# A change to a kernel

A Trainium2 kernel in raw Bass. Each change is traced through the code before it is run; then its result is given, and at the end why.

## The inputs

From the reference program:

~~~python
kernel_name = 'mk_gnn_resnorm_d1_gnn_r8_658456'
_drawn_inputs = setup_inputs
def setup_inputs(seed: int=0):
    np.random.seed(seed)
    _w = jnp.asarray
    def _rec_inputs():
        import jax
        import jax.numpy as jnp
        _gk = jax.random.key(seed)
        x = -0.0005121 + 1.001 * jax.random.normal(jax.random.fold_in(_gk, 1), (12500, 64), jnp.float32)
        src = jax.random.randint(jax.random.fold_in(_gk, 2), (400000,), 0, 12500, jnp.int32)
        dst = jnp.minimum((12500 * jax.random.uniform(jax.random.fold_in(_gk, 3), (400000,)) ** 2.0).astype(jnp.int32), 99999)
        _o = jnp.argsort(dst, stable=True)
        src = src[_o]
        dst = dst[_o]
        edge_attr_64 = -9.77346e-05 + 0.999888 * jax.random.normal(jax.random.fold_in(_gk, 12), (400000, 64), jnp.float32)
        return (x, src, dst, edge_attr_64)
    x, src, dst, edge_attr_64 = _rec_inputs()
    def _L0_gnn_setup():
        import jax, jax.numpy as jnp
        import numpy as np
        N_NODES = 6250
        N_EDGES = 100000
        NDIM_IN = 64
        EDIM = 64
        NDIM_OUT = 64
        key = jax.random.key(seed)
        ks = jax.random.split(key, 8)
        def xav(k, shape):
            fan_in, fan_out = (shape[0], shape[-1])
            std = np.sqrt(2.0) * np.sqrt(2.0 / (fan_in + fan_out))
            return jax.random.normal(k, shape, dtype=jnp.float32) * std
        return {'nfeats': jax.random.normal(ks[0], (N_NODES, NDIM_IN), dtype=jnp.float32), 'efeats': jax.random.normal(ks[1], (N_EDGES, EDIM), dtype=jnp.float32), 'W_ne': xav(ks[2], (NDIM_IN + EDIM, NDIM_OUT)), 'W_attn': xav(ks[3], (2 * NDIM_IN + EDIM, 1)), 'b_attn': jnp.zeros((1,), dtype=jnp.float32), 'W_out': xav(ks[4], (NDIM_IN + NDIM_OUT, NDIM_OUT)), 'src': jax.random.randint(ks[5], (N_EDGES,), 0, N_NODES, dtype=jnp.int64 if jax.config.jax_enable_x64 else jnp.int32), 'dst': jax.random.randint(ks[6], (N_EDGES,), 0, N_NODES, dtype=jnp.int64 if jax.config.jax_enable_x64 else jnp.int32)}
    _L0_gnn_all = _L0_gnn_setup()
    _L0_gnn_in = {k: v for k, v in _L0_gnn_all.items() if k in ('W_ne', 'W_attn', 'b_attn', 'W_out')}
    del _L0_gnn_all
    return {'x': x, 'src': src, 'dst': dst, 'edge_attr_64': edge_attr_64, 'L0_gnn_W_ne': _L0_gnn_in['W_ne'], 'L0_gnn_W_attn': _L0_gnn_in['W_attn'], 'L0_gnn_b_attn': _L0_gnn_in['b_attn'], 'L0_gnn_W_out': _L0_gnn_in['W_out']}
def setup_inputs(seed=0):
    import zlib
    import numpy as np
    out = dict(_drawn_inputs(seed))
    spreads = {}
    factors = {}
    for name, (base, spread) in spreads.items():
        noise = np.random.default_rng([zlib.crc32(name.encode()), seed]).standard_normal(out[name].shape)
        drawn = base * np.exp(spread * noise) if base else spread * noise
        out[name] = jnp.asarray(drawn.astype(out[name].dtype))
    for name, factor in factors.items():
        out[name] = (out[name] * factor).astype(out[name].dtype)
    return out
~~~

## The kernel

This version passes the check below. Parts that the changes do not touch are left out, as marked.

~~~python
from contextlib import ExitStack
import concourse.bass as bass
from concourse import mybir
F32 = mybir.dt.float32
I32 = mybir.dt.int32
U32 = mybir.dt.uint32
ALU = mybir.AluOpType
ACT = mybir.ActivationFunctionType
AX = mybir.AxisListType.X
AXY = mybir.AxisListType.XY
P = 128
J = 8
ST = P * J
RING = 10
LAG = 2
LEAD = 3
AHEAD = 3
F = 64
# ... lines 19 to 23 left out
AW = 2 * XW
SLOPE = 0.01
EPS = 1e-5
FAR = 2.0 ** 48
UNSEEN = 1e24
# ... lines 29 to 34 stand in the diff
    NL = N - (NB - 1) * P
    NT = -(-E // ST)
    JL = (E - (NT - 1) * ST) // P
    TURNS = (NT - 1) // RING
# ... lines 39 to 48 stand in the diff
    with ctx:
        def sb(name, shape, dt=F32):
            return ctx.enter_context(nc.sbuf_tensor(name, shape, dt))
        def ps(name, shape, dt=F32):
            return ctx.enter_context(nc.psum_tensor(name, shape, dt))
        def sem(name):
            return ctx.enter_context(nc.semaphore(name))
# ... lines 56 to 58 left out
        ident = sb("ident", [P, P])
        pcol_i = sb("pcol_i", [P, 1], I32)
        pcol = sb("pcol", [P, 1])
        wcol_i = sb("wcol_i", [P, NB + 1], I32)
        wshift = sb("wshift", [P, NB + 1])
# ... lines 64 to 71 left out
        wz = sb("wz", [P, F])
        xt = sb("xt", [P, NB, F])
        y1 = sb("y1", [P, NB + 2, F])
        y0 = y1[:, 2:NB + 2, :]
        acc = sb("acc", [P, (NB + 1) * AW])
        accv = acc[:, :].rearrange("p (b f) -> p b f", f=AW)
# ... lines 78 to 84 left out
        ubc = sb("ubc", [P, 2, ST])
        dnone = sb("dnone", [P, ST - JL * P], I32)
        trip = sb("trip", [1, TC * P * 2], I32)
        lowf = sb("lowf", [P, NT, 2])
        nidbias = sb("nidbias", [P, NT])
        half = sb("half", [P, NT, 2])
# ... lines 91 to 95 left out
        prod = sb("prod", [P, J * 2 * F])
        u = sb("u", [P, 2, J])
        um = sb("um", [P, ST])
        e1 = sb("e1", [P, ST])
        zb = sb("zb", [P, ST])
        zT = dbc[:, :, :].bitcast(F32)
        pT = sb("pT", [P, 2, 512])
        nbias = sb("nbias", [P, 1])
# ... lines 104 to 106 left out
        cmax = sb("cmax", [P, 1])
        nn = sb("nn", [P, 1])
# ... lines 109 to 118 stand in the diff
        psS = ps("psS", [P, ST])
        psT = ps("psT", [P, 2, 512])
        psG = ps("psG", [P, 512])
        psM = ps("psM", [P, 512])
# ... lines 123 to 128 stand in the diff
        dt_in = sem("dt_in")
        d_in = [sem(f"d_in{r}") for r in range(2)]
# ... lines 131 to 138 left out
        out_done = sem("out_done")
# ... lines 140 to 153 left out
        y_ready = sem("y_ready")
        y_copied = sem("y_copied")
# ... lines 156 to 164 left out
        prod_done = sem("prod_done")
        cmax_done = sem("cmax_done")
        nbias_done = sem("nbias_done")
# ... lines 168 to 170 left out
        added = sem("added")
        rescaled = sem("rescaled")
# ... lines 173 to 200 stand in the diff
        @block.sync
        def _(sp):
            full = NT - 1
            def load_src(t, s):
                sp.dma_start(srcs[:, s, :], edge_rows(src, t).rearrange("(p j) -> p j", j=J).bitcast(U32)).then_inc(idx_in[s], 16)
            def load_ef(t, s):
                sp.dma_start(Ve[:, s, :, :], (ef[bass.ds(t * ST, ST), :]).rearrange("(p j) f -> p j f", j=J)).then_inc(ef_in[s], 16)
            def load_dst(t, r):
                sp.dma_start(dbc[:, r, :], edge_rows(dst, t).rearrange("(a e) -> a e", a=1).broadcast_to((P, ST))).then_inc(d_in[r], 16)
            def store_scores(n, r):
                sp.wait_ge(u_done, n + 1)
                sp.dma_start(scores[r, :].rearrange("(p j) -> p j", j=J), u[:, r, :]).then_inc(u_out, 16)
            def spread_scores(n, r):
                sp.wait_ge(u_out, 16 * n + 16)
# ... lines 215 to 247 left out
            def step(k, s):
                t, n, r = RING * k + s, RING * k + (s - RING + LEAD), (s + LEAD) % 2
                store_scores(n, r)
                load_dst(n, r)
                spread_scores(n, r)
                if not isinstance(k, int) or s + AHEAD < RING:
                    ahead = (s + AHEAD) % RING
                    sp.wait_ge(h_in[ahead], 16 * J * (k + (1 if s + AHEAD >= RING else 0)))
                    load_src(t + AHEAD, ahead)
                sp.wait_ge(v_free[s], freed(s, k))
                load_ef(t, s)
# ... lines 259 to 277 stand in the diff
            sp.wait_ge(u_done, full + 1)
            sp.dma_start(scores[full % 2, 0:JL * P].rearrange("(p j) -> p j", j=JL), u[:, full % 2, 0:JL]).then_inc(u_out, 16)
            sp.wait_ge(dnone_set, 1)
# ... lines 281 to 297 stand in the diff
            nc.gpsimd.memset(ident[:, :], 0.0).then_inc(pool_step, 1)
            step += 1
            pool.wait_ge(pool_step, step)
# ... lines 301 to 304 left out
            nc.gpsimd.iota(wcol_i[:, :], pattern=[[1, NB + 1]], base=0, channel_multiplier=0).then_inc(consts, 1)
            def gather(s, n):
                for j in range(n):
                    nc.gpsimd.indirect_dma_start(Vx[:, s, j, 1:XW], None, x[:, :],
                                                 bass.IndirectOffsetOnAxis(ap=srcs[:, s, j:j + 1], axis=0)).then_inc(h_in[s], 16)
# ... lines 310 to 329 left out
        def _(act):
# ... lines 331 to 337 left out
            for c, (b, n) in enumerate(chunks):
                last = b + n == NB
# ... lines 340 to 360 left out
            def x_pair(n):
                nc.scalar.copy(xs[:, :], xt[:, bass.ds(2 * n, 2), :].rearrange("p b f -> p (b f)")).then_inc(xs_ready, 1)
            act.sem_inc(y_copied, 1)
            g = act.alloc_register("g_act")
            coming = [act.alloc_register(f"coming_count_act{i}") for i in range(RING)]
            act.reg_mov(g, 1)
            def weights_out(i):
                act.wait_ge(turned, g)
                nc.scalar.copy(pT[:, i, :], psT[:, i, :]).then_inc(pt[i], 1)
            def supertile(k, s, ahead):
                t = RING * k + s
                windows = act.snap(coming[s], min_val=1, max_val=NB)
                if ahead:
                    act.wait_ge(d_in[s % 2], 16 * (RING // 2 * k + s // 2) + 16)
                else:
# ... lines 376 to 386 stand in the diff
                    nc.scalar.activation(psE[:, :], um[:, :], ACT.Exp, bias=ebias[:, 1:2], scale=SLOPE)
# ... lines 388 to 393 stand in the diff
            act.wait_ge(trip_in, 16)
            act.wait_ge(node_set, 1)
            with act.Fori(0, YT) as k:
# ... lines 397 to 402 left out
                        y_pair(YS * k + s)
            with act.Fori(YT, TURNS) as k:
# ... lines 405 to 443 stand in the diff
            def step(ins):
                steps[0] += 1
                ins.then_inc(dve_step, 1)
                dve.wait_ge(dve_step, steps[0])
            nc.vector.memset(wo_xx[:, :], 0.0).then_inc(wo_cleared, 1)
            nc.vector.memset(xt[:, NB - 1, :], 0.0).then_inc(xpad, 1)
# ... lines 450 to 455 left out
            nc.vector.memset(slopes[:, 0:1], -1.0)
            nc.vector.memset(slopes[:, 1:2], -SLOPE)
# ... lines 458 to 463 stand in the diff
                step(nc.vector.tensor_tensor(prod[:, 0:n * F].rearrange("p (b f) -> p b f", f=F), xt[:, b:b + n, 0:F],
                                             wa[:, w * F:(w + 1) * F].unsqueeze(1).broadcast_to((P, n, F)), ALU.mult))
                return nc.vector.tensor_reduce(dest, prod[:, 0:n * F].rearrange("p (b f) -> p b f", f=F), AX, ALU.add)
# ... lines 467 to 491 left out
            def edge_product(s):
                for k, rows in enumerate((Vx[:, s, :, 1:XW], Ve[:, s, :, :])):
                    last = nc.vector.tensor_tensor(prod[:, k * J * F:(k + 1) * J * F].rearrange("p (j f) -> p j f", f=F), rows,
# ... lines 495 to 499 left out
            for s in range(2):
                dve.wait_ge(ef_in[s], 16)
                dve.wait_ge(h_in[s], 16 * J)
# ... lines 503 to 505 left out
            nc.vector.memset(acc[:, 0:TC * ST], 0.0).then_inc(acc_cleared, 1)
# ... lines 507 to 509 left out
            step(nc.vector.tensor_scalar(wshift[:, :], wshift[:, :], -P * FAR, None, ALU.mult))
            dve.wait_ge(lowf_in, 16)
            step(nc.vector.tensor_scalar(half[:, :, 1], lowf[:, :, 1], pcol[:, 0:1], None, ALU.is_gt))
# ... lines 513 to 518 stand in the diff
            nc.vector.memset(psE[:, :], 0.0)
            step(nc.vector.memset(zb[:, :], 0.0))
            step(nc.vector.memset(psT[:, :, :], 0.0))
            dve.sem_inc(turned, 1)
# ... lines 523 to 528 stand in the diff
            g = dve.alloc_register("g_dve")
            tile_of = [dve.alloc_register(f"t_{i}_before") for i in range(LAG + 1)]
            block_of = [dve.alloc_register(f"b_{i}_before") for i in range(LAG + 1)]
            scored = dve.alloc_register("scored")
            produced = dve.alloc_register("produced")
            coming_block = [dve.alloc_register(f"coming_block{i}") for i in range(RING)]
            coming_count = [dve.alloc_register(f"coming_count{i}") for i in range(RING)]
# ... lines 536 to 546 left out
            def share_out(tb):
                dve.wait_ge(turned, g)
                nc.vector.tensor_tensor(shares, psG[:, 0:AW].unsqueeze(1).broadcast_to((P, 2, AW)),
                                        half[:, bass.ds(tb, 1), :].rearrange("p a k -> p (a k)").unsqueeze(2).broadcast_to((P, 2, AW)), ALU.mult).then_inc(merged, 1)
            def merge(bb):
                dve.wait_ge(merged, g)
                nc.vector.tensor_tensor(accv[:, bass.ds(bb, 2), :], accv[:, bass.ds(bb, 2), :], shares, ALU.add).then_inc(added, 1)
            def rescale(bb):
                dve.wait_ge(added, g)
                nc.vector.tensor_tensor(accv[:, bass.ds(bb, 2), :], accv[:, bass.ds(bb, 2), :], alpha[:, :].unsqueeze(2).broadcast_to((P, 2, AW)), ALU.mult).then_inc(rescaled, 1)
            def pass_on():
                for i in range(LAG, 0, -1):
                    dve.reg_mov(tile_of[i], tile_of[i - 1])
# ... lines 560 to 566 stand in the diff
                dve.reg_mov(block_of[0], coming_block[s])
                dve.reg_mov(tile_of[0], t)
                dve.reg_mov(scored, 16 * (RING // 2 * k + s // 2) + 16)
# ... lines 570 to 575 stand in the diff
                                            half[:, ts, :].rearrange("p a k -> p (a k)").unsqueeze(2).broadcast_to((P, 2, 3)), ALU.mult).then_inc(wn0, 1)
                    dve.wait_ge(wn0, g)
                    nc.vector.tensor_tensor(wnode[:, :], picked[:, 0, :], picked[:, 1, :], ALU.add)
                    dve.wait_ge(lowf_in, 16)
                    dve.wait_ge(u_in[r], scored)
                    dve.wait_ge(sq_done, g)
                    nc.vector.tensor_tensor_reduce(out=um[:, :], in0=ubc[:, r, :], in1=psS[:, :], scale=1.0, scalar=-3e38,
                                                   op0=ALU.subtract, op1=ALU.max, accum_out=cmax[:, :]).then_inc(cmax_done, 1)
                    dve.wait_ge(cmax_done, g)
                    nc.vector.scalar_tensor_tensor(bounds[:, :], slopes[:, :], cmax[:, 0:1], wnode[:, :], ALU.mult, ALU.add).then_inc(bounds_done, 1)
                    dve.wait_ge(bounds_done, g)
                    nc.vector.tensor_reduce(nn[:, :], bounds[:, :], AX, ALU.min).then_inc(nn_done, 1)
                    dve.wait_ge(nn_done, g)
                    nc.vector.scalar_tensor_tensor(node[:, bass.ds(b, 2), 2], keep[:, ts, :].rearrange("p a k -> p (a k)"), nn[:, 0:1], node[:, bass.ds(b, 2), 2],
                                                   ALU.add, ALU.min).then_inc(node_set, 1)
                    share_out(tb)
# ... lines 592 to 597 stand in the diff
                    if not isinstance(t, int):
                        dve.reg_mov(produced, t + 3)
                    dve.wait_ge(h_in[s2], 16 * J * k2 + 16 * (J if left != 2 else JL))
                    if y_steps is not None:
                        dve.wait_ge(y_ready, y_steps + 1)
                    edge_product(s2).then_inc(prod_done, 1)
                    dve.wait_ge(prod_done, done)
                    edge_score(r).then_inc(u_done, 1)
# ... lines 606 to 623 stand in the diff
            dve.wait_ge(alpha_done, g)
            share_out(tb)
# ... lines 626 to 628 left out
            b, tb, bb, bb1 = offsets()
            share_out(tb)
# ... lines 631 to 671 stand in the diff
            pe.wait_ge(w_in, 16 * 6)
            nc.tensor.transpose(psG[0:F, 0:P], wne[:, :], ident[:, :]).then_inc(wt_ready, 1)
# ... lines 674 to 679 left out
            def y_pair(n):
                pe.wait_ge(xs_ready, n + 1)
                pe.wait_ge(y_copied, n + 1)
                y_turn()
                y_multiply().then_inc(y_ready, 1)
            g = pe.alloc_register("g_pe")
            coming = [pe.alloc_register(f"coming_pe{i}") for i in range(RING)]
            pe.reg_mov(g, 2)
            pe.sem_inc(y_ready, 1)
            def turn(i, n):
                for j in range(4 * i, min(n, 4 * i + 4)):
                    last = nc.tensor.transpose(psT[:, i, (j - 4 * i) * P:(j - 4 * i + 1) * P],
                                               e1[:, 0:n * P].rearrange("q (p j) -> q j p", j=n)[:, j, :], ident[:, :])
                return last
            def multiply(i, s, n):
                for j in range(4 * i, min(n, 4 * i + 4)):
                    last = nc.tensor.matmul(psG[:, 0:AW], pT[:, i, (j - 4 * i) * P:(j - 4 * i + 1) * P],
# ... lines 697 to 701 left out
            def window(s, n):
# ... lines 703 to 706 left out
                pe.wait_ge(pt[0], g)
                multiply(0, s, n)
# ... lines 709 to 716 stand in the diff
            pe.wait_ge(trip_in, 16)
            with pe.Fori(0, YT) as k:
                counts(k)
                for s in range(RING):
                    if s < YS:
                        pe.wait_ge(prod_done, RING * k + s + 3)
                        y_pair(YS * k + s)
                    supertile(RING * k + s, s, True)
# ... lines 725 to 758 stand in the diff
    import numpy as _np
# ... lines 760 to 774 left out
~~~

## The check

Each version is built for the chip and then run in the instruction-level simulator with its race detector on. The run must end, and the outputs must be finite and agree with the reference within bounds. A version can fail by a data race, a semaphore race, a deadlock, NaN or inf, wrong values, a read of memory that it has not written, or a refusal by the build. The simulator fills memory that was never written with NaN and refuses most reads of bytes that still belong to an earlier tile.

## Change 1, to the kernel above

~~~diff
--- before.py
+++ after.py
@@ -29,6 +29,7 @@
 KEEP = 1e30
 TINY = 1e-30
 CB = 14
+BACK = 6
 def graph_attention(nc, x, src, dst, ef, w_ne, w_att, b_att, w_out, out):
     N, E = x.shape[0], src.shape[0]
     NB = -(-N // P)
@@ -39,10 +40,12 @@
     PAIRS = NB // 2
     YT = YS = 7
     TC = -(-NT // P)
-    OCT = NB // 8
-    NR = NB - 8 * OCT
+    EVENTS = (TURNS - YT) * RING // 2
+    LAST = NB - BACK
+    assert NT + 3 * EVENTS <= J * 2 * F
+    GROUP = RING // 2
     assert TURNS * RING == NT - 1 and JL * P + (NT - 1) * ST == E and 4 < JL < J
-    assert 0 < NR <= 4 and OCT >= 4 and OCT % 2 == 0 and E >= ST
+    assert E >= ST and 4 < BACK <= 8 and 0 < LAST and TURNS > YT + 2
     assert YT * YS == PAIRS and 2 * PAIRS == NB and YS <= RING and YT < TURNS - 1
     chunks = [(b, min(CB, NB - b)) for b in range(0, NB, CB)]
     ctx = ExitStack()
@@ -109,10 +112,25 @@
         ebias = sb("ebias", [P, 3])
         alpha = sb("alpha", [P, 2])
         picked = sb("picked", [P, 2, 3])
-        rl = sb("rl", [P, NB])
-        mean = sb("mean", [P, 8])
-        var = sb("var", [P, NB])
-        rstd = sb("rstd", [P, NB])
+        zs = sb("zs", [P, P])
+        zTs = sb("zTs", [P, P])
+        fl = sb("fl", [P, BACK])
+        fm = sb("fm", [P, BACK])
+        fv = sb("fv", [P, BACK])
+        fs = sb("fs", [P, BACK])
+        rs = sb("rs", [P, BACK])
+        ro = sb("ro", [P, GROUP, F])
+        fy = prod[:, 0:BACK * F]
+        fr = prod[:, BACK * F:2 * BACK * F]
+        fout = sb("fout", [P, GROUP, F])
+        nidlast = sb("nidlast", [P, 1])
+        firsts = prod[0:1, 0:NT]
+        ones = prod[0:1, NT:NT + EVENTS]
+        reach = prod[0:1, NT + EVENTS:NT + 2 * EVENTS]
+        final = prod[0:1, NT + 2 * EVENTS:NT + 3 * EVENTS]
+        fint = sb("fint", [1, EVENTS + GROUP + 1], I32)
+        ends_f = sb("ends_f", [1, 2])
+        ends = sb("ends", [1, 2], I32)
         raw = acc[:, :].bitcast(I32)
         dst_t = raw[:, 0:TC * ST].rearrange("p (c e) -> p c e", c=TC)
         psE = ps("psE", [P, ST])
@@ -123,6 +141,8 @@
         wa_v = psM[:, 0:2 * F].rearrange("p (k f) -> p k f", f=F)
         xT_y = psM[:, P:2 * P]
         y_out = psM[:, 2 * P:3 * P]
+        z_out = psM[:, P:P + F]
+        zT_ps = psM[:, 3 * P:4 * P]
         w_in = sem("w_in")
         x_in = [sem(f"x_in{c}") for c in range(len(chunks))]
         xr_in = sem("xr_in")
@@ -173,28 +193,33 @@
         alpha_done = sem("alpha_done")
         u_done = sem("u_done")
         all_merged = sem("all_merged")
-        rl_ready = sem("rl_ready")
-        h_ready = sem("h_ready")
+        table = sem("table")
+        zs_ready = sem("zs_ready")
         z_turned = sem("z_turned")
         z_copied = sem("z_copied")
-        o_ready = sem("o_ready")
-        o_read = sem("o_read")
-        cen_done = sem("cen_done")
-        relu_done = sem("relu_done")
-        sum_done = sem("sum_done")
-        sq_ready = sem("sq_ready")
-        sq_summed = sem("sq_summed")
-        var_done = sem("var_done")
+        z_done = sem("z_done")
+        fin_l = sem("fin_l")
+        fin_rl = sem("fin_rl")
+        fin_y = sem("fin_y")
+        fin_r = sem("fin_r")
+        fin_m = sem("fin_m")
+        fin_c = sem("fin_c")
+        fin_s = sem("fin_s")
+        fin_w = sem("fin_w")
+        fin_q = sem("fin_q")
         std_ready = sem("std_ready")
-        rstd_done = sem("rstd_done")
-        rows_ready = sem("rows_ready")
+        rs_ready = sem("rs_ready")
+        scaled = sem("scaled")
+        rows_out = [sem(f"rows_out{q}") for q in range(GROUP)]
+        late_out = sem("late_out")
+        back_turned = sem("back_turned")
+        back_copied = sem("back_copied")
+        back_done = sem("back_done")
+        back_var = sem("back_var")
+        back_std = sem("back_std")
+        back_rows = sem("back_rows")
         def freed(s, k):
             return k + (1 if s == RING - 1 else 0)
-        def width(o):
-            return 8 if not isinstance(o, int) or 0 <= o < OCT else NR if o == OCT else 0
-        def octets(octet, late):
-            for o in range(OCT + 1 + late):
-                octet(o, o % 2)
         block = ctx.enter_context(nc.Block())
         def edge_rows(dram, t):
             return dram[bass.ds(t * ST, ST)] if not isinstance(t, int) else dram[t * ST:(t + 1) * ST]
@@ -259,19 +284,42 @@
             for s in range(AHEAD):
                 sp.wait_ge(h_in[s], 16 * J)
                 load_src(RING + s, s)
-            with sp.Fori(1, TURNS - 1) as k:
+            blocks = [sp.alloc_register(f"block_sp{q}") for q in range(GROUP)]
+            def finished(k):
+                at = GROUP * (k - YT - 2)
+                sp.load(blocks, fint[0:1, bass.ds(at, GROUP)] if not isinstance(k, int) else fint[0:1, at:at + GROUP])
+            def store_rows(k, q):
+                m = k - YT - 2
+                at = sp.snap(blocks[q], min_val=0, max_val=NB - 3)
+                sp.wait_ge(rows_out[q - 1], 16 * (m + 3) if q else 16 * (m + 2))
+                sp.wait_ge(scaled, m + 2)
+                sp.dma_start(out[bass.ds(at * P, P), :], ro[:, q, :]).then_inc(rows_out[q], 16)
+            with sp.Fori(1, YT + 2) as k:
                 for s in range(RING):
                     step(k, s)
+            sp.wait_ge(table, 1)
+            with sp.Fori(YT + 2, TURNS - 1) as k:
+                finished(k)
+                for s in range(RING):
+                    step(k, s)
+                    if 0 < s <= GROUP:
+                        store_rows(k, s - 1)
+            finished(TURNS - 1)
             for s in range(RING):
                 if s == RING - AHEAD:
                     sp.wait_ge(h_in[0], 16 * J * TURNS)
                     sp.dma_start(srcs[:, 0, 0:JL], src[full * ST:E].rearrange("(p j) -> p j", j=JL).bitcast(U32)).then_inc(idx_in[0], 16)
                 step(TURNS - 1, s)
+                if 0 < s <= GROUP:
+                    store_rows(TURNS - 1, s - 1)
+            finished(TURNS)
             for s in range(RING - LEAD):
                 n = full - RING + LEAD + s
                 store_scores(n, n % 2)
                 load_dst(n, n % 2)
                 spread_scores(n, n % 2)
+                if 0 < s <= GROUP:
+                    store_rows(TURNS, s - 1)
                 if s == 0:
                     sp.wait_ge(v_free[0], TURNS)
                     sp.dma_start(Ve[:, 0, 0:JL, :], ef[full * ST:E, :].rearrange("(p j) f -> p j f", j=JL)).then_inc(ef_in[0], 16)
@@ -281,17 +329,15 @@
             sp.dma_start(dbc[:, full % 2, 0:JL * P], dst[full * ST:E].rearrange("(a e) -> a e", a=1).broadcast_to((P, JL * P))).then_inc(d_in[full % 2], 16)
             sp.dma_start(dbc[:, full % 2, JL * P:ST], dnone[:, :]).then_inc(d_in[full % 2], 16)
             spread_scores(full, full % 2)
-            for o in range(OCT):
-                sp.wait_ge(rows_ready, o + 1)
-                sp.dma_start(out[o * 8 * P:(o + 1) * 8 * P, :].rearrange("(b p) f -> p b f", p=P), y0[:, 8 * o:8 * o + 8, :]).then_inc(out_done, 16)
-            sp.wait_ge(rows_ready, OCT + 1)
-            n = NR - 1
-            outs = OCT + 1
-            if n:
-                sp.dma_start(out[8 * OCT * P:(NB - 1) * P, :].rearrange("(b p) f -> p b f", p=P), y0[:, 8 * OCT:NB - 1, :]).then_inc(out_done, 16)
-                outs += 1
+            finished(TURNS + 1)
+            for q in range(GROUP):
+                store_rows(TURNS + 1, q)
+            for q in range(GROUP):
+                sp.wait_ge(rows_out[q], 16 * (TURNS - YT) + 32)
+            sp.wait_ge(back_rows, 1)
+            sp.dma_start(out[LAST * P:(NB - 1) * P, :].rearrange("(b p) f -> p b f", p=P), y0[:, LAST:NB - 1, :]).then_inc(out_done, 16)
             sp.dma_start(out[(NB - 1) * P:N, :], y0[0:NL, NB - 1, :]).then_inc(out_done, 16)
-            sp.wait_ge(out_done, 16 * outs)
+            sp.wait_ge(out_done, 32)
         @block.gpsimd
         def _(pool):
             step = 0
@@ -376,11 +422,23 @@
                     act.wait_ge(d_in[s % 2], 16 * (t // 2) + 32)
                 with act.Fori(0, windows) as w:
                     act.wait_ge(lowf_in, 16)
-                    nc.scalar.activation(nbias[:, :], nidbias[:, bass.ds(t, 1)], ACT.Identity, bias=wshift[:, bass.ds(w, 1)]).then_inc(nbias_done, 1)
+                    if ahead:
+                        nc.scalar.activation(nbias[:, :], nidbias[:, bass.ds(t, 1)], ACT.Identity, bias=wshift[:, bass.ds(w, 1)]).then_inc(nbias_done, 1)
+                    else:
+                        here = act.snap(at_block, min_val=0, max_val=NB - 1)
+                        nc.scalar.activation(nbias[:, :], nidlast[:, :], ACT.Identity, bias=wshift[:, bass.ds(here, 1)]).then_inc(nbias_done, 1)
                     act.wait_ge(nbias_done, g)
                     nc.scalar.activation(psS[:, :], dbc[:, s % 2, :], ACT.Square, bias=nbias[:, 0:1], scale=FAR).then_inc(sq_done, 1)
                     weights_out(0)
                     weights_out(1)
+                    if not ahead:
+                        act.wait_ge(z_turned, late)
+                        nc.scalar.copy(zTs[:, :], zT_ps).then_inc(z_copied, 1)
+                        act.wait_ge(scaled, late_rows)
+                        rows = act.snap(of_block, min_val=0, max_val=NB - 3)
+                        act.dma_start(out[bass.ds(rows * P, P), :], ro[:, GROUP - 1, :]).then_inc(late_out, 16)
+                        act.reg_add(late_rows, late_rows, 1)
+                        act.reg_add(sent, sent, 16)
                     act.wait_ge(nn_done, g)
                     nc.scalar.activation(ebias[:, :], wnode[:, :], ACT.Identity, bias=nn[:, 0:1], scale=-1.0).then_inc(ebias_done, 1)
                     act.wait_ge(ebias_done, g)
@@ -388,6 +446,13 @@
                     nc.scalar.activation(zb[:, :], um[:, :], ACT.Exp, bias=ebias[:, 0:1]).then_inc(e_done, 1)
                     act.wait_ge(rescaled, g)
                     nc.scalar.activation(alpha[:, :], half[:, bass.ds(t, 1), :].rearrange("p a k -> p (a k)"), ACT.Exp, scale=ebias[:, 2:3]).then_inc(alpha_done, 1)
+                    if not ahead:
+                        act.reg_add(of_block, at_block, -BACK)
+                        act.reg_alu(of_block, of_block, 0, ALU.max)
+                        act.reg_add(at_block, at_block, 1)
+                        act.wait_ge(fin_q, late)
+                        nc.scalar.activation(fs[:, GROUP - 1:GROUP], fv[:, GROUP - 1:GROUP], ACT.Sqrt).then_inc(std_ready, 1)
+                        act.reg_add(late, late, 1)
                     act.reg_add(g, g, 1)
             def counts(k):
                 act.load(coming, trip[0:1, bass.ds(2 * RING * k, 2 * RING)].rearrange("a (t k) -> a t k", k=2)[:, :, 1])
@@ -405,39 +470,35 @@
                 counts(k)
                 for s in range(RING):
                     supertile(k, s, True)
+                    if s % 2:
+                        act.wait_ge(z_turned, GROUP * (k - YT) + s // 2 + 2)
+                        nc.scalar.copy(zTs[:, :], zT_ps).then_inc(z_copied, 1)
+                act.wait_ge(fin_q, GROUP * (k - YT) + GROUP)
+                nc.scalar.activation(fs[:, 0:GROUP], fv[:, 0:GROUP], ACT.Sqrt).then_inc(std_ready, 1)
+            act.wait_ge(z_done, EVENTS + 1)
             act.wait_ge(y_ready, PAIRS + 2)
             nc.scalar.copy(y1[:, NB:NB + 2, :].rearrange("p b f -> p (b f)"), y_out).then_inc(y_copied, 1)
-            act.load(coming[0:1], trip[0:1, 2 * NT - 1:2 * NT])
+            at_block, late, late_rows, of_block, sent = (act.alloc_register(n) for n in ("at_block", "late_act", "late_rows", "of_block_act", "sent"))
+            act.reg_mov(sent, 16)
+            act.wait_ge(table, 1)
+            act.load([at_block, coming[0]], ends[0:1, 0:2])
+            act.load([of_block], fint[0:1, EVENTS - 1:EVENTS])
+            act.reg_mov(late, EVENTS + 2)
+            act.reg_mov(late_rows, TURNS - YT + 2)
+            act.wait_ge(rows_out[GROUP - 1], 16 * (TURNS - YT) + 32)
             supertile(TURNS, 0, False)
             weights_out(0)
             weights_out(1)
-            act.sem_inc(z_copied, 2)
-            act.sem_inc(h_ready, 2)
-            def octet(o, par):
-                w, w1, w2, w3 = width(o), width(o - 1), width(o - 2), width(o - 3)
-                for i in range(-(-w // 4)):
-                    m = min(4, w - 4 * i)
-                    act.wait_ge(z_turned, 2 * o + i + 5)
-                    if i == 0:
-                        act.wait_ge(o_ready, o + 1)
-                    nc.scalar.copy(zT[:, par, 512 * i:512 * i + m * P], psT[:, i, 0:m * P]).then_inc(z_copied, 1)
-                if w3:
-                    blk3 = bass.ds(8 * (o - 3), w3)
-                    act.wait_ge(var_done, o - 2)
-                    nc.scalar.activation(rstd[:, blk3], var[:, blk3], ACT.Sqrt).then_inc(std_ready, 1)
-                if w1:
-                    if o == 1:
-                        act.wait_ge(rl_ready, 1)
-                    act.wait_ge(o_ready, o + 2)
-                    for j in range(w1):
-                        last = nc.scalar.mul((zb, e1)[par][:, j * F:(j + 1) * F], psE[:, (1 - par) * 512 + j * F:(1 - par) * 512 + (j + 1) * F],
-                                             rl[:, 8 * (o - 1) + j:8 * (o - 1) + j + 1])
-                    last.then_inc(h_ready, 1)
-                if w2:
-                    act.wait_ge(cen_done, o - 1)
-                    nc.scalar.activation(ubc[:, par, 0:w2 * F].rearrange("p (b f) -> p b f", f=F), y0[:, bass.ds(8 * (o - 2), w2), :],
-                                         ACT.Square).then_inc(sq_ready, 1)
-            octets(octet, 3)
+            act.wait_ge(scaled, late_rows)
+            rows = act.snap(of_block, min_val=0, max_val=NB - 3)
+            act.dma_start(out[bass.ds(rows * P, P), :], ro[:, GROUP - 1, :]).then_inc(late_out, 16)
+            act.reg_add(sent, sent, 16)
+            act.wait_ge(back_turned, 1)
+            nc.scalar.copy(pT[:, 0, :], psT[:, 0, :])
+            nc.scalar.copy(pT[:, 1, 0:(BACK - 4) * P], psT[:, 1, 0:(BACK - 4) * P]).then_inc(back_copied, 1)
+            act.wait_ge(late_out, sent)
+            act.wait_ge(back_var, 1)
+            nc.scalar.activation(fs[:, :], fv[:, :], ACT.Sqrt).then_inc(back_std, 1)
         @block.vector
         def _(dve):
             steps = [0]
@@ -458,6 +519,10 @@
             nc.vector.memset(slopes[:, 2:3], 0.0)
             nc.vector.memset(low[:, :, :], 0.0)
             nc.vector.memset(xsT[:, :], 0.0)
+            nc.vector.memset(zTs[:, :], 0.0)
+            nc.vector.memset(fout[:, :, :], 0.0)
+            nc.vector.memset(fs[:, :], 1.0)
+            nc.vector.memset(fint[:, :], 0)
             step(nc.vector.memset(u[:, :, :], 0.0))
             nc.vector.memset(acc[:, TC * ST:], 0.0).then_inc(acc_cleared, 1)
             def dot(b, n, w, dest):
@@ -513,6 +578,8 @@
             step(nc.vector.tensor_scalar(half[:, :, 0], half[:, :, 1], -1.0, 1.0, ALU.mult, ALU.add))
             step(nc.vector.scalar_tensor_tensor(nidbias[:, :], half[:, :, 1], float(P), lowf[:, :, 0], ALU.mult, ALU.add))
             step(nc.vector.tensor_scalar(nidbias[:, :], nidbias[:, :], pcol[:, 0:1], -FAR, ALU.add, ALU.mult))
+            step(nc.vector.tensor_scalar(nidlast[:, :], half[:, NT - 1:NT, 1], float(P), pcol[:, 0:1], ALU.mult, ALU.add))
+            step(nc.vector.tensor_scalar(nidlast[:, :], nidlast[:, :], -FAR, None, ALU.mult))
             step(nc.vector.tensor_scalar(keep[:, :, :], half[:, :, :], -KEEP, KEEP, ALU.mult, ALU.add))
             dve.wait_ge(wz_copied, 1)
             nc.vector.memset(psG[:, :], 0.0)
@@ -523,6 +590,12 @@
             dve.sem_inc(e_done, 1)
             dve.sem_inc(alpha_done, 1)
             dve.sem_inc(prod_done, 2)
+            dve.sem_inc(z_done, 1)
+            dve.sem_inc(z_turned, 1)
+            dve.sem_inc(z_copied, 1)
+            dve.sem_inc(std_ready, 1)
+            for q in range(GROUP):
+                dve.sem_inc(rows_out[q], 32)
             dve.wait_ge(acc_cleared, 2)
             dve.sem_inc(node_set, 1)
             dve.wait_ge(trip_in, 16)
@@ -560,7 +633,74 @@
                     dve.reg_mov(block_of[i], block_of[i - 1])
                 dve.reg_add(block_of[0], block_of[0], 1)
                 dve.reg_add(g, g, 1)
-            def supertile(k, s, left, y_steps=None):
+            fe = dve.alloc_register("finishing")
+            fp = dve.alloc_register("preparing")
+            finish = [dve.alloc_register(f"finish{q}") for q in range(GROUP + 2)]
+            dve.reg_mov(fe, 1)
+            dve.reg_mov(fp, 1)
+            fd = dve.alloc_register("scaling")
+            dve.reg_mov(fd, 1)
+            def prepare(f):
+                b = bass.ds(f, 1)
+                dve.wait_ge(z_turned, fp)
+                nc.vector.tensor_scalar(fl[:, 0:1], accv[:, b, 0], TINY, None, ALU.max).then_inc(fin_l, 1)
+                dve.wait_ge(fin_l, fp)
+                nc.vector.reciprocal(fl[:, 0:1], fl[:, 0:1]).then_inc(fin_rl, 1)
+                dve.wait_ge(fin_rl, fp)
+                nc.vector.tensor_scalar(zs[:, :], accv[:, b, 1:1 + 2 * F].rearrange("p b f -> p (b f)"), fl[:, 0:1], None, ALU.mult).then_inc(zs_ready, 1)
+                dve.reg_add(fp, fp, 1)
+            def finish_block(f, q, product):
+                b = bass.ds(f, 1)
+                dve.wait_ge(z_done, product)
+                nc.vector.tensor_tensor(fy[:, 0:F], z_out, y0[:, b, :].rearrange("p b f -> p (b f)"), ALU.add).then_inc(fin_y, 1)
+                dve.wait_ge(fin_y, fe)
+                nc.vector.scalar_tensor_tensor(fr[:, 0:F], fy[:, 0:F], 0.0, xt[:, b, :].rearrange("p b f -> p (b f)"), ALU.max, ALU.add).then_inc(fin_r, 1)
+                dve.wait_ge(fin_r, fe)
+                nc.vector.tensor_reduce(fm[:, 0:1], fr[:, 0:F], AX, ALU.add).then_inc(fin_m, 1)
+                dve.wait_ge(fin_m, fe)
+                nc.vector.scalar_tensor_tensor(fout[:, q, :], fm[:, 0:1].broadcast_to((P, F)), -1.0 / F, fr[:, 0:F], ALU.mult, ALU.add).then_inc(fin_c, 1)
+                dve.wait_ge(fin_c, fe)
+                nc.vector.tensor_tensor(fy[:, 0:F], fout[:, q, :], fout[:, q, :], ALU.mult).then_inc(fin_s, 1)
+                dve.wait_ge(fin_s, fe)
+                nc.vector.tensor_reduce(fv[:, q:q + 1], fy[:, 0:F], AX, ALU.add).then_inc(fin_w, 1)
+                dve.wait_ge(fin_w, fe)
+                nc.vector.tensor_scalar(fv[:, q:q + 1], fv[:, q:q + 1], 1.0 / F, EPS, ALU.mult, ALU.add).then_inc(fin_q, 1)
+                dve.reg_add(fe, fe, 1)
+            def finish_one(k, q):
+                dve.wait_ge(y_copied, PAIRS + 1)
+                finish_block(dve.snap(finish[q], min_val=0, max_val=NB - 3), q, fe)
+            def scale(q, n):
+                nc.vector.reciprocal(rs[:, q:q + n], fs[:, q:q + n]).then_inc(rs_ready, 1)
+                dve.wait_ge(rs_ready, fd)
+                nc.vector.tensor_tensor(ro[:, q:q + n, :], fout[:, q:q + n, :], rs[:, q:q + n].unsqueeze(2).broadcast_to((P, n, F)), ALU.mult).then_inc(scaled, 1)
+                dve.reg_add(fd, fd, 1)
+            def scale_group(k):
+                dve.wait_ge(std_ready, k - YT + 1)
+                for q in range(GROUP):
+                    dve.wait_ge(rows_out[q], 16 * (k - YT + 1))
+                scale(0, GROUP)
+            def scale_late():
+                dve.wait_ge(std_ready, late_std)
+                dve.wait_ge(late_out, late)
+                scale(GROUP - 1, 1)
+                dve.reg_add(late_std, late_std, 1)
+                dve.reg_add(late, late, 16)
+            def tabulate():
+                step(nc.vector.tensor_copy(firsts[:, :], trip[0:1, 0:2 * NT].rearrange("a (t k) -> a t k", k=2)[:, :, 0]))
+                d = 1
+                while d < NT:
+                    step(nc.vector.tensor_tensor(firsts[:, 0:NT - d], firsts[:, 0:NT - d], firsts[:, d:NT], ALU.min))
+                    d *= 2
+                step(nc.vector.memset(ones[:, :], 1.0))
+                step(nc.vector.tensor_scalar(reach[:, :], firsts[:, RING * YT:RING * YT + 2 * EVENTS:2], float(NB - 3), None, ALU.min))
+                step(nc.vector.tensor_tensor_scan(final[:, :], ones[:, :], reach[:, :], 0.0, ALU.add, ALU.min))
+                step(nc.vector.tensor_copy(fint[:, 3:EVENTS + 3], final[:, :]))
+                step(nc.vector.tensor_copy(ends_f[:, 1:2], trip[0:1, 2 * NT - 2:2 * NT - 1]))
+                step(nc.vector.tensor_scalar(ends_f[:, 0:1], final[:, EVENTS - 3:EVENTS - 2], float(BACK - 2), ends_f[:, 1:2], ALU.add, ALU.min))
+                step(nc.vector.tensor_scalar(ends_f[:, 1:2], ends_f[:, 0:1], -1.0, float(NB), ALU.mult, ALU.add))
+                step(nc.vector.tensor_copy(ends[:, :], ends_f[:, :]))
+                dve.sem_inc(table, 1)
+            def supertile(k, s, left, y_steps=None, finishing=False):
                 t = RING * k + s
                 s2, k2 = (s + 2) % RING, k + (s + 2) // RING
                 r = s % 2
@@ -570,6 +710,9 @@
                 with dve.Fori(0, coming_count[s]):
                     b, tb, bb, bb1 = offsets()
                     ts = bass.ds(t, 1)
+                    if left == 0:
+                        prepare(dve.snap(of_block, min_val=0, max_val=LAST - 1))
+                        scale_late()
                     weigh()
                     dve.wait_ge(node_set, g)
                     nc.vector.tensor_tensor(picked[:, :, :], node[:, bass.ds(b, 2), :],
@@ -592,6 +735,18 @@
                     merge(bb)
                     rescale(bb1)
                     pass_on()
+                    if left == 0:
+                        finish_block(dve.snap(of_block, min_val=0, max_val=LAST - 1), GROUP - 1, product)
+                        dve.reg_add(product, product, 1)
+                        dve.reg_add(at_block, at_block, 1)
+                        dve.reg_add(of_block, at_block, -BACK)
+                        dve.reg_alu(of_block, of_block, 0, ALU.max)
+                if finishing and s == 0:
+                    scale_group(k)
+                if finishing and s % 2 == 0:
+                    finish_one(k, s // 2)
+                if finishing and s % 2 == 1:
+                    prepare(dve.snap(finish[s // 2 + 2], min_val=0, max_val=NB - 3))
                 if left >= 2:
                     done = t + 3 if isinstance(t, int) else produced
                     dve.wait_ge(ef_in[s2], 16 * k2 + 16)
@@ -606,18 +761,36 @@
                     dve.wait_ge(u_done, done)
             def counts(k):
                 dve.load([r for pair in zip(coming_block, coming_count) for r in pair], trip[0:1, bass.ds(2 * RING * k, 2 * RING)])
+            def finished(k):
+                at = GROUP * (k - YT)
+                dve.load(finish, fint[0:1, bass.ds(at, GROUP + 2)] if not isinstance(k, int) else fint[0:1, at:at + GROUP + 2])
             with dve.Fori(0, YT) as k:
                 counts(k)
                 for s in range(RING):
                     supertile(k, s, RING, YS * k + min(s, YS))
+            tabulate()
             with dve.Fori(YT, TURNS - 1) as k:
                 counts(k)
+                finished(k)
                 for s in range(RING):
-                    supertile(k, s, RING, PAIRS + 1 if s == 0 else None)
+                    supertile(k, s, RING, PAIRS + 1 if s == 0 else None, True)
             counts(TURNS - 1)
+            finished(TURNS - 1)
             for s in range(RING):
-                supertile(TURNS - 1, s, RING - s)
-            dve.load([coming_block[0], coming_count[0]], trip[0:1, 2 * NT - 2:2 * NT])
+                supertile(TURNS - 1, s, RING - s, None, True)
+            dve.sem_inc(prod_done, 1)
+            dve.wait_ge(y_copied, PAIRS + 2)
+            scale_group(TURNS)
+            at_block, of_block, late, late_std, product = (dve.alloc_register(n) for n in ("at_block_dve", "of_block_dve", "late_dve", "late_std", "product"))
+            dve.load([coming_block[0], coming_count[0]], ends[0:1, 0:2])
+            dve.wait_ge(rows_out[GROUP - 1], 16 * (TURNS - YT) + 32)
+            dve.sem_inc(late_out, 16)
+            dve.reg_mov(late, 16)
+            dve.reg_mov(late_std, TURNS - YT + 1)
+            dve.reg_mov(product, EVENTS + 2)
+            dve.reg_mov(at_block, coming_block[0])
+            dve.reg_add(of_block, at_block, -BACK)
+            dve.reg_alu(of_block, of_block, 0, ALU.max)
             supertile(TURNS, 0, 0)
             b, tb, bb, bb1 = offsets()
             weigh()
@@ -631,41 +804,26 @@
             merge(bb)
             dve.wait_ge(added, g)
             dve.sem_inc(all_merged, 1)
-            step(nc.vector.tensor_scalar(rl[:, :], accv[:, 0:NB, 0], TINY, None, ALU.max))
-            nc.vector.reciprocal(rl[:, :], rl[:, :]).then_inc(rl_ready, 1)
-            dve.sem_inc(o_read, 2)
-            dve.wait_ge(y_copied, PAIRS + 2)
-            def octet(o, par):
-                w, w1, w2 = width(o), width(o - 1), width(o - 2)
-                if w:
-                    rows = y0[:, bass.ds(8 * o, w), :]
-                    prodv = prod[:, 0:w * F].rearrange("p (b f) -> p b f", f=F)
-                    dve.wait_ge(h_ready, o + 3)
-                    nc.vector.tensor_tensor(rows, rows, (e1, zb)[par][:, 0:w * F].rearrange("p (b f) -> p b f", f=F), ALU.add).then_inc(o_read, 1)
-                if w1:
-                    blk1 = bass.ds(8 * (o - 1), w1)
-                    dve.wait_ge(sq_ready, o)
-                    nc.vector.tensor_reduce(var[:, blk1], ubc[:, 1 - par, 0:w1 * F].rearrange("p (b f) -> p b f", f=F), AX, ALU.add).then_inc(sq_summed, 1)
-                if w:
-                    dve.wait_ge(o_read, o + 3)
-                    nc.vector.scalar_tensor_tensor(prodv, rows, 0.0, xt[:, bass.ds(8 * o, w), 0:F], ALU.max, ALU.add).then_inc(relu_done, 1)
-                if w1:
-                    dve.wait_ge(sq_summed, o)
-                    nc.vector.tensor_scalar(var[:, blk1], var[:, blk1], 1.0 / F, EPS, ALU.mult, ALU.add).then_inc(var_done, 1)
-                if w:
-                    dve.wait_ge(relu_done, o + 1)
-                    nc.vector.tensor_reduce(mean[:, 0:w], prodv, AX, ALU.add).then_inc(sum_done, 1)
-                if w2:
-                    blk2 = bass.ds(8 * (o - 2), w2)
-                    dve.wait_ge(std_ready, o - 1)
-                    nc.vector.reciprocal(rstd[:, blk2], rstd[:, blk2]).then_inc(rstd_done, 1)
-                if w:
-                    dve.wait_ge(sum_done, o + 1)
-                    nc.vector.scalar_tensor_tensor(rows, mean[:, 0:w].unsqueeze(2).broadcast_to((P, w, F)), -1.0 / F, prodv, ALU.mult, ALU.add).then_inc(cen_done, 1)
-                if w2:
-                    dve.wait_ge(rstd_done, o - 1)
-                    nc.vector.tensor_tensor(y0[:, blk2, :], y0[:, blk2, :], rstd[:, blk2].unsqueeze(2).broadcast_to((P, w2, F)), ALU.mult).then_inc(rows_ready, 1)
-            octets(octet, 2)
+            scale_late()
+            rows = y0[:, LAST:NB, :]
+            def wide(a):
+                return a[:, :].rearrange("p (b f) -> p b f", f=F)
+            def spread(a):
+                return a[:, :].unsqueeze(2).broadcast_to((P, BACK, F))
+            step(nc.vector.tensor_scalar(fl[:, :], accv[:, LAST:NB, 0], TINY, None, ALU.max))
+            step(nc.vector.reciprocal(fl[:, :], fl[:, :]))
+            dve.wait_ge(back_done, 1)
+            step(nc.vector.tensor_tensor(wide(fy), psE[:, 0:BACK * F].rearrange("p (b f) -> p b f", f=F), spread(fl), ALU.mult))
+            step(nc.vector.tensor_tensor(wide(fy), wide(fy), rows, ALU.add))
+            step(nc.vector.scalar_tensor_tensor(wide(fr), wide(fy), 0.0, xt[:, LAST:NB, :], ALU.max, ALU.add))
+            step(nc.vector.tensor_reduce(fm[:, :], wide(fr), AX, ALU.add))
+            step(nc.vector.scalar_tensor_tensor(rows, spread(fm), -1.0 / F, wide(fr), ALU.mult, ALU.add))
+            step(nc.vector.tensor_tensor(wide(fy), rows, rows, ALU.mult))
+            step(nc.vector.tensor_reduce(fv[:, :], wide(fy), AX, ALU.add))
+            nc.vector.tensor_scalar(fv[:, :], fv[:, :], 1.0 / F, EPS, ALU.mult, ALU.add).then_inc(back_var, 1)
+            dve.wait_ge(back_std, 1)
+            step(nc.vector.reciprocal(rs[:, :], fs[:, :]))
+            nc.vector.tensor_tensor(rows, rows, spread(rs), ALU.mult).then_inc(back_rows, 1)
         @block.tensor
         def _(pe):
             pe.wait_ge(pool_step, 2)
@@ -709,8 +867,24 @@
                 pe.wait_ge(pt[1], g)
                 multiply(1, s, n)
                 pe.reg_add(g, g, 1)
+            def z_multiply():
+                return nc.tensor.matmul(z_out, zTs[:, :], wz[:, :], start=True, stop=True)
+            def z_turn():
+                return nc.tensor.transpose(zT_ps, zs[:, :], ident[:, :])
+            def z_step(k, q):
+                pe.wait_ge(prod_done, RING * k + 2 * q + 4)
+                pe.wait_ge(z_copied, GROUP * (k - YT) + q + 1)
+                z_multiply().then_inc(z_done, 1)
+                pe.wait_ge(zs_ready, GROUP * (k - YT) + q + 1)
+                z_turn().then_inc(z_turned, 1)
             def supertile(t, s, ahead):
                 with pe.Fori(0, coming[s]):
+                    if not ahead:
+                        pe.wait_ge(zs_ready, late)
+                        z_turn().then_inc(z_turned, 1)
+                        pe.reg_add(late, late, 1)
+                        pe.wait_ge(z_copied, late)
+                        z_multiply().then_inc(z_done, 1)
                     window(s, J if ahead else JL)
                 if not isinstance(t, int):
                     pe.sem_inc(v_free[(s - 1) % RING], 1)
@@ -725,34 +899,26 @@
             pe.wait_ge(y_copied, PAIRS + 1)
             pe.wait_ge(prod_done, RING * YT + 2)
             y_multiply().then_inc(y_ready, 1)
+            pe.wait_ge(table, 1)
             with pe.Fori(YT, TURNS) as k:
                 counts(k)
                 for s in range(RING):
+                    if s % 2:
+                        z_step(k, s // 2)
                     supertile(RING * k + s, s, True)
-            pe.load(coming[0:1], trip[0:1, 2 * NT - 1:2 * NT])
+            late = pe.alloc_register("late_pe")
+            pe.load(coming[0:1], ends[0:1, 1:2])
+            pe.reg_mov(late, EVENTS + 1)
             supertile(NT - 1, 0, False)
             nc.tensor.transpose(psT[:, 0, 0:P], ident[:, :], ident[:, :]).then_inc(turned, 1)
-            pe.sem_inc(z_turned, 4)
-            pe.sem_inc(o_ready, 2)
-            def octet(o, par):
-                w, w1 = width(o), width(o - 1)
-                if o == 0:
-                    pe.wait_ge(all_merged, 1)
-                for i in range(-(-w // 4)):
-                    pe.wait_ge(z_copied, 2 * o + i + 1)
-                    m = min(4, w - 4 * i)
-                    for j in range(m):
-                        last = nc.tensor.transpose(psT[:, i, j * P:(j + 1) * P], accv[:, 8 * o + 4 * i + j, 1:1 + 2 * F], ident[:, :])
-                    last.then_inc(z_turned, 1)
-                if w1:
-                    pe.wait_ge(h_ready, o)
-                    for i in range(-(-w1 // 4)):
-                        pe.wait_ge(z_copied, 2 * o + i + 1)
-                        for j in range(4 * i, min(w1, 4 * i + 4)):
-                            last = nc.tensor.matmul(psE[:, (1 - par) * 512 + j * F:(1 - par) * 512 + (j + 1) * F], zT[:, 1 - par, j * P:(j + 1) * P],
-                                                    wz[:, :], start=True, stop=True)
-                    last.then_inc(o_ready, 1)
-            octets(octet, 1)
+            pe.wait_ge(all_merged, 1)
+            for j in range(BACK):
+                last = nc.tensor.transpose(psT[:, j // 4, (j % 4) * P:(j % 4 + 1) * P], accv[:, LAST + j, 1:1 + 2 * F], ident[:, :])
+            last.then_inc(back_turned, 1)
+            pe.wait_ge(back_copied, 1)
+            for j in range(BACK):
+                last = nc.tensor.matmul(psE[:, j * F:(j + 1) * F], pT[:, j // 4, (j % 4) * P:(j % 4 + 1) * P], wz[:, :], start=True, stop=True)
+            last.then_inc(back_done, 1)
 _INS = ['x', 'src', 'dst', 'edge_attr_64', 'L0_gnn_W_ne', 'L0_gnn_W_attn', 'L0_gnn_b_attn', 'L0_gnn_W_out']
 _OUTS = [((12500, 64), 'float32')]
 def kernel(**inputs):
~~~

### Trace

1. The diff in order.
- Constants: BACK=6, EVENTS, LAST and GROUP=5 replace the octets.
- SBUF: zs, zTs, fl, fm, fv, fs, rs, ro, fout, fint and ends are new. fy, fr, firsts, ones, reach and final are views of `prod`.
- PSUM: z_out and zT_ps are in psM. There are new semaphores.
- SP: `finished` and `store_rows` per turn, and a new tail.
- ACT: nidlast for the last tile, the zTs copy, grouped and late Sqrt, late stores.
- DVE: memsets, initial increments, prepare, finish_block, scale, tabulate, late loop, back tail.
- PE: z_step, late z work, back tail.

2. Sizes. NB=98, NT=391, JL=5, TURNS=39, EVENTS=160, LAST=92. `NT + 3 * EVENTS` is 871, within 1024. fy and fr take 768 columns of prod. fint has 166 entries. DVE's last read starts at 155 and takes 7 entries (155..161). SP's last read takes 155..159. All are inside.

3. Is the table written before it is read? `tabulate()` follows turn 6, where `dve.wait_ge(u_done, done)` has closed the last reader of prod. Every write there is stepped. SP and PE wait on `table`; ACT waits on it before ends and fint. DVE's own loads follow the stepped copies. That closes.

4. SP and DVE over ro. rows_out starts at 32. `scale_group(k)` needs 16*(k-6): 16 at k=7, 32 at k=8 and 48 at k=9. SP stores m=0 at k=9, s=1..5, with `scaled >= 2`, which DVE gives at tile 80. DVE cannot finish tile 89 before SP's step 9,6 loads its dst, so those stores were issued by then. There is no cycle. Repeated blocks in `out` are serialised by the wait on `rows_out[q - 1]`.

5. psM bank. PE does z_multiply, then z_turn, before window s=2q+1. DVE's finish_one at s=2q+2 follows a window whose `wait_ge(turned, g)` needs PE's window after that z_turn. Its `sq_done` wait puts ACT's copy of zT_ps earlier too, ACT being FIFO with that copy before the next Square. In the other direction, PE waits `prod_done` 10k+2q+4, which follows finish_one of s=2q. The bank accesses are separated.

6. Which block does `prepare` read? Event e uses fint[e], that is final[e-3], and is prepared at tile 70+2e-3. final is min(previous+1, reach), and for final[e-3] reach is the smallest first block from tile 70+2e-6 on, at most NB - 3. When f is visited for the last time, tile 70+2e-4 starts at f+1 or later, and lag 2 has merged tile 70+2e-5. The last visit therefore sees a complete block. Earlier visits may see a block that is still being accumulated.

7. Is an earlier visit ordered against those updates? dst is about 12500*u*u, so block 3 covers roughly tiles 68.5 to 79. reach starts at 3, so final begins 1, 2, 3, 3. Event 5 is prepared in turn 7 at s=7, tile 77, with f=final[2]=3. The preceding DVE window ends with:
`merge(bb)`
`rescale(bb1)`
`pass_on()`
rescale writes `accv[:, bass.ds(bb1, 2), :]`. By its name and the shift in pass_on, bb1 is the block one window back, tile 76, also block 3; the body of `offsets()` is left out. rescale writes all AW columns, column 0 included.

8. What stands between that write and the read? pass_on only moves registers. The next DVE work is `dve.wait_ge(z_turned, fp)` and then `tensor_scalar(fl[:, 0:1], accv[:, b, 0], ...)`. For event 5, the fourth prepare (events 2, 3, 4, 5), fp=4. z_turned has its initial 1 plus three transposes, the last in PE's step before window 75. That increment does not depend on rescale of tile 77. There is no wait on `rescaled`, and no DVE instruction lies between whose completion is awaited. The Trainium skill's Vector engine page says that the DRAIN does not make a same-engine read after write safe. The kernel itself guards merge to rescale with `dve.wait_ge(added, g)`. The read of accv column 0 is unordered with the rescale. The following zs read is later, behind fin_l and fin_rl, and is covered.

9. Would the next window have been safe? There share_out runs first and its `merged` count is awaited before accv is touched. prepare has no such intermediate. The same pattern recurs on many odd tiles while reach stays on a block.

10. Late counts. z_turned has 1+160, and the late z_turn gives 162, matching `act.reg_mov(late, EVENTS + 2)`. z_copied and z_done agree with 162. PE's zs_ready wait is 161, and prepare gives 160+1.

11. fin_q uses the same ACT register. It has no initial increment: ACT's last main wait is 5*31+5=160, which matches 160 events. The first late finish_block makes it 161, but `act.wait_ge(fin_q, late)` asks for 162 before `act.reg_add(late, late, 1)`. A second finish_block would need `scale_late` with std_ready at least 34. std_ready is 33 and ACT is the engine that raises it. With a single late window, DVE's tail stops at its second `share_out`, waiting for `turned`: PE, which raises it, waits for `pt[0]` from ACT's `weights_out` behind the `fin_q` wait. ACT and DVE wait on each other for ever, at tile 390.

12. Remaining places. Late stores on ACT wait for `scaled` 34, which the first scale_late gives after scale_group made 33. The late prepare reads at least six blocks behind the window, clear of its rescale. The back tail is stepped, and psE is free after all_merged.

13. Weighing. Two faults stand. The hang of step 11 is certain if the run gets that far. The unordered rescale and prepare of steps 7 and 8 is met near tile 77, in turn 7, on every schedule, because both instructions are adjacent on DVE. A race detector should report it long before the last tile. What remains uncertain is the omitted body of offsets() and the detector's strictness within one engine; failing that, the result would be the hang. The forecast is a data race on acc.

Verdict before the run: it fails with a data race (chance of passing: 3 in 100).

### Result

The version failed with a data race.

~~~text
PsumBankConflict: PSUM bank conflict (core 0): DVE READ(psM) and the earlier PE WRITE(psM) both use PSUM bank 7, partitions 0-31, and nothing orders them: the earlier instruction is PE instruction #1221 and engine DVE is only synchronized with PE instructions through #1212.
Prior Instruction I-7144 :  PE Matmult wait:S[prod_done]>=72 out=[dt.float32@psM_set+256:[[512, 128], [1, 128]]] in=[dt.float32@wo_xx_set:[[128, 128], [1, 128]], dt.float32@xsT_set:[[128, 128], [1, 128]]] start_tensor_calc=True stop_tensor_calc=True tile_size=(128, 128) tile_position=(0, 0)  update:S[y_ready]++1
Current Instruction I-4255 : DVE TensorTensor out=[dt.float32@prod_set:[[1024, 128], [1, 64]]] in=[dt.float32@psM_set+128:[[512, 128], [1, 64]], dt.float32@y1_set:R[DVE_tmp_4262][[6400, 128], [1, 64]]] op=AluOpType.add  update:S[fin_y]++1
~~~

## Trying a fix

DVE reads z_out in psM for `fin_y` while PE's last `y_multiply` (#1221, `prod_done` >= 72) may still write that bank. At tile 70, `finish_one` waits for `y_copied` 50 and `z_done` 1, the initial count. The window's `turned` wait likely reaches only tile 69's transposes (#1212); eight matmuls and #1221 follow. The change put this read before the old `y_ready` wait of PAIRS + 2, which guards only `edge_product`. That count must precede the read, so `finish_one` is the place. Two faults from the trace need mending too: steps 7 and 8, where `prepare` needs `rescaled`; and step 11, where `fin_q` reaches 161 against 162. One initial `fin_q` increment, with one added to the main wait, matches the late count.

~~~diff
--- before.py
+++ after.py
@@ -474,5 +474,5 @@
                         act.wait_ge(z_turned, GROUP * (k - YT) + s // 2 + 2)
                         nc.scalar.copy(zTs[:, :], zT_ps).then_inc(z_copied, 1)
-                act.wait_ge(fin_q, GROUP * (k - YT) + GROUP)
+                act.wait_ge(fin_q, GROUP * (k - YT) + GROUP + 1)
                 nc.scalar.activation(fs[:, 0:GROUP], fv[:, 0:GROUP], ACT.Sqrt).then_inc(std_ready, 1)
             act.wait_ge(z_done, EVENTS + 1)
@@ -595,4 +595,5 @@
             dve.sem_inc(z_copied, 1)
             dve.sem_inc(std_ready, 1)
+            dve.sem_inc(fin_q, 1)
             for q in range(GROUP):
                 dve.sem_inc(rows_out[q], 32)
@@ -669,4 +670,5 @@
             def finish_one(k, q):
                 dve.wait_ge(y_copied, PAIRS + 1)
+                dve.wait_ge(y_ready, PAIRS + 2)
                 finish_block(dve.snap(finish[q], min_val=0, max_val=NB - 3), q, fe)
             def scale(q, n):
@@ -735,4 +737,6 @@
                     merge(bb)
                     rescale(bb1)
+                    if finishing and s % 2 == 1:
+                        dve.wait_ge(rescaled, g)
                     pass_on()
                     if left == 0:
~~~

`y_ready` 51 comes from the very matmul that conflicts, and PE needs only DVE's finished tile 69, DVE's window of tile 70, which stands before `finish_one`, and ACT's copies to issue it, so no cycle appears. The `rescaled` wait uses g before `pass_on` raises it. With the initial increment `fin_q` is 161 after the main turns and 162 after the first late block, as ACT asks. The risks are an initial count in left-out lines and a further race in the long late loop or tail. Chance of passing: 77 in 100.

The patched version passed the check.

The pass confirms that the three mends together suffice, not that each was needed; no chip ran them. They cure the bank fault. The `y_ready` wait matters only to event 0. The `rescaled` wait stands in the loop over windows, so every window of an odd tile from turn 7 waits, though only the last one comes just before `prepare`. The `turned` reach is guessed from left-out lines. "PE needs only" omits SP's dst load, likely needed for ACT's copies.

## Why change 1 failed

The Trainium skill's PSUM page decides it: two engines on one bank and quadrant need an order, and disjoint columns do not help. It has a TensorE write overlapping a VectorE read raise PSUM_COLLISION and mostly return wrong data, so a chip run whose accesses overlap is harmed (not run). Before the change, DVE's loop read psM only in `edge_product`, which the old `y_ready` wait guards; ACT alone took this product, behind `act.wait_ge(y_ready, PAIRS + 2)`.

The trace in hindsight. The forecast was right, but by a wrong cause: steps 7, 8 and 13 blame acc near tile 77, while the reported pair is in psM at tile 70.

Step 5, "The bank accesses are separated", is false. It paired z_step with finish_one and missed the one-off y_multiply between PE's loops.

Step 7 guessed bb1, since `offsets()` is left out. The missing wait after rescale is real in the printed code, and the patched version adds `dve.wait_ge(rescaled, g)`. Step 11 recounts correctly; the patched version removes that hang with an initial `fin_q` increment. The failing run reached neither fault, and the passing run had both mended, so neither was seen in a run.

To carry over. When a change adds a reader to a shared PSUM bank, list every access to that bank and quadrant by the other engines, one-off multiplies between loops included. Check that some chain of waits orders each of them against the new read, and do not count an initial increment as finished work. One wait may cover several accesses.
